# A change to a kernel

A Trainium2 kernel in Tile. Each change is traced through the code before it is run; then its result is given, and at the end why.

## The inputs

The reference program's inputs, by name, type and shape:

~~~text
x: float32 [16, 128, 512]
ctx_512: float32 [16, 128, 128]
L0_ffn_gate_weight: float32 [32, 512]
L0_ffn_e_bias: float32 [32]
L0_ffn_w1: float32 [32, 256, 512]
L0_ffn_w2: float32 [32, 512, 256]
L0_ffn_w3: float32 [32, 256, 512]
L0_ffn_shared_w1: float32 [256, 512]
L0_ffn_shared_w2: float32 [512, 256]
L0_ffn_shared_w3: float32 [256, 512]
~~~

## The kernel

This version passes the check below. Parts that the changes do not touch are left out, as marked.

~~~python
from contextlib import ExitStack, nullcontext
import concourse.bass as bass
import concourse.tile as tile
from concourse import mybir
from concourse.bass import ts
from concourse.masks import make_identity
from concourse._compat import with_exitstack
F32 = mybir.dt.float32
F16 = mybir.dt.float16
I32 = mybir.dt.int32
AF = mybir.ActivationFunctionType
ALU = mybir.AluOpType
AX = mybir.AxisListType
PSUM = bass.MemoryType.PSUM
DRAM = bass.MemoryType.DRAM
P = 128
EPS = 1e-5
HD = 16
G = 4
# ... lines 20 to 24 left out
NW = 3
ROOM = [704, 660, 640, 628, 616, 608, 604, 600, 596, 584, 580, 560, 544, 540, 540, 536]
ROOM += [528, 520, 512, 512, 508, 500, 496, 492, 488, 480, 480, 472, 464, 460, 448, 440]
CAPS = (
    [704, 672] + [640] * 3 + [608] * 6 + [576] + [544] * 6 + [512] * 7 + [480] * 5 + [448] * 2
)
ORDER = [18, 0, 11, 1, 29, 2, 3, 4]
ORDER += [r for k in range(6) for r in (5 + k, 12 + k)]
ORDER += [*range(19, 29), 30, 31]
# ... lines 34 to 37 left out
def tile_xattn_moe(
    ctx: ExitStack,
# ... lines 40 to 52 left out
):
    nc = tc.nc
    B, S, D = x.shape
    E, _, ND, I = w1.shape
    NI = I // P
    KV = D // HD // G
    NT = B
    NTB = NT // 4
    TB = 512
    GE = E // NG
    begins = [sum(CAPS[r] for r in ORDER[:k]) for k in range(E + 1)]
    begin_of = {r: begins[k] for k, r in enumerate(ORDER)}
    NS = begins[E] // P
    const = ctx.enter_context(tc.tile_pool(name="const", bufs=1))
    x_only = ctx.enter_context(ExitStack())
    xpool = x_only.enter_context(tc.tile_pool(name="xp", bufs=1, side="right"))
    xtp = ctx.enter_context(tc.tile_pool(name="xt", bufs=1))
    xnp = ctx.enter_context(tc.tile_pool(name="xnp", bufs=3))
# ... lines 71 to 78 stand in the diff
        nc.vector.bn_stats(st, xs[b])
        nc.vector.bn_aggr(mv[:, norm[b], :], st)
    def layernorm_rstd(first, n, eng=nc.vector):
        ve = xnp.tile([P, B], F32, tag="ve", name="ve")[:, 0:n]
        eng.tensor_scalar(ve, mv[:, first : first + n, 1], EPS, None, ALU.add)
        r = xnp.tile([P, B], I32, tag="r", name="r")[:, 0:n]
        eng.tensor_scalar(
            r, ve.bitcast(I32), -0.5, float(0x5F1FFFF9), ALU.mult, ALU.add
# ... lines 87 to 89 left out
        to = rstd[:, first : first + n]
        c1, c2 = 0.703952253, 0.703952253 * 2.38924456
        if eng is nc.vector:
            z = xnp.tile([P, B], F32, tag="z", name="z")[:, 0:n]
            eng.scalar_tensor_tensor(h, r, -c1, r, ALU.mult, ALU.mult)
# ... lines 95 to 99 left out
            eng.scalar_tensor_tensor(to, h, 1.875, r, ALU.add, ALU.mult)
        else:
# ... lines 102 to 104 left out
            eng.tensor_scalar(h, h, -c1, c2, ALU.mult, ALU.add)
# ... lines 106 to 111 left out
            eng.tensor_tensor(to, h, r, ALU.mult)
    def normalized(out, of, b, norm, eng=nc.vector):
        n = norm[b]
        eng.tensor_scalar(out, of, mv[:, n, 0:1], rstd[:, n : n + 1], ALU.subtract, ALU.mult)
    def normalized_T(b, dst, ps_tr):
        xn = xnp.tile([P, D], F32, tag="xn2", name="xn", bufs=4)
        normalized(xn, xs[b], b, FIRST)
        tr = ps_tr.tile([P, ND, P], F32, tag="tr", name="tr")
        for k in range(ND):
            nc.tensor.transpose(tr[:, k, :], xn[:, ts(k, P)], ident)
# ... lines 122 to 128 stand in the diff
    FIRST = [*range(12), *range(15, 18), 21]
    SECOND = [*range(12, 15), *range(18, 21), *range(22, 2 * B)]
    logits = const.tile([P, NT, E], F32, name="logits")
    gw = const.tile([P, ND, E], F32, name="gw")
    eb = const.tile([P, E], F32, name="eb")
    sup = const.tile([P, 2, ND, I], F32, name="sup")
    sdn = const.tile([P, NI, D], F32, name="sdn")
    rows = dram.tile([NT * P, D + E], F32, name="rows")
    not_small = const.tile([1, 1], I32, name="not_small")
    token = const.tile([P, NS], I32, name="token")
# ... lines 139 to 143 left out
    def iota(shape, pattern, mult, dtype, name, base=0):
        i = ints.tile(shape, I32, tag="i", name="i")
        nc.gpsimd.iota(i, pattern, base=base, channel_multiplier=mult)
        f = rc.tile(shape, dtype, name=name)
        nc.gpsimd.tensor_copy(f, i)
        return f
    def fixed(shape, dtype, name, value):
        t = rc.tile(shape, dtype, name=name)
# ... lines 152 to 160 left out
    in_order = ctx.enter_context(ExitStack())
    in_order.enter_context(tc.manual_schedule(engines=ORDERED))
# ... lines 163 to 167 left out
    ints = ctx.enter_context(tc.tile_pool(name="ints", bufs=2))
    slot_r = iota([P, P], [[1, P]], 0, F16, "slot_r")
    slice_q = iota([P, NS], [[1, NS]], 0, F16, "slice_q")
# ... lines 171 to 176 left out
    before = fixed([P, P], F16, "before", 0.0)
# ... lines 178 to 187 left out
    def gate_rows(b, eng):
        xn = xnp.tile([P, D], F32, tag="xn2", name="xn2", bufs=4)
        normalized(xn, xs[b], b, SECOND, eng)
        nc.sync.dma_start(rows[ts(b, P), 0:D], xn)
        xn2[b] = xn
    def gate_turn(b, tr, copy=nc.scalar.copy):
        xn = xn2.pop(b)
        for k in range(ND):
            nc.tensor.transpose(tr[:, k, :], xn[:, ts(k, P)], ident)
        copy(xnT[b // 4][:, :, ts(b % 4, P)], tr)
    def gate_logits(b, ps_lg):
        cols = ts(b % 4, P)
        lg = ps_lg.tile([P, 2 * P], F32, tag="lg", name="lg")[:, 0:E]
        for k in range(ND):
            nc.tensor.matmul(
                lg,
                lhsT=xnT[b // 4][:, k, cols],
                rhs=gw[:, k, :],
                start=(k == 0),
# ... lines 207 to 213 stand in the diff
        for w, acc in ((0, g), (1, u)):
            for d in range(ND):
                nc.tensor.matmul(
                    acc,
                    lhsT=sup[:, w, d, ts(i, P)],
                    rhs=xnT[k][:, d, :],
                    start=(d == 0),
                    stop=(d == ND - 1),
                )
                if d == ND - 1 and w == 0:
                    later.append(lambda: nc.scalar.activation(sl, g, AF.Silu))
                if d == ND - 1 and w == 1:
                    products.append(
                        lambda: nc.vector.tensor_tensor(acts[k][:, i, :], sl, u, ALU.mult)
                    )
                yield
    HP = 2 * HD
    NJ = KV // 2
    quarter = [slice(4 * k, 4 * k + 4) for k in range(NTB)]
    def attention_small():
        with ExitStack() as ph:
            kpool = ph.enter_context(tc.tile_pool(name="kp", bufs=1))
            ap2 = ph.enter_context(tc.tile_pool(name="ap2", bufs=2))
# ... lines 237 to 239 left out
            ps_lg = ph.enter_context(tc.tile_pool(name="ps_lg", bufs=1, space=PSUM))
# ... lines 241 to 252 left out
            for half, eng in enumerate((nc.sync, nc.scalar)):
                rows_of_half = slice(half * P // 2, (half + 1) * P // 2)
# ... lines 255 to 260 left out
            for k in range(1, NTB):
# ... lines 262 to 272 left out
            def keep_warm(n):
                for _ in range(n):
# ... lines 275 to 277 left out
            odd = kpool.tile([P, 2], F32, name="odd")
            for i in range(2):
                nc.vector.tensor_reduce(
                    odd[:, i : i + 1],
# ... lines 282 to 287 left out
            def keys(k, i):
                nc.scalar.activation(
                    kzs[k % 2][:, :, i, :], cTs[:, quarter[k], :], AF.Copy, scale=odd[:, i : i + 1]
# ... lines 291 to 294 left out
            def values_of(k):
                (nc.gpsimd.tensor_copy if k else nc.scalar.copy)(
# ... lines 297 to 299 left out
            kn = kpool.tile([P, NTB, 4 * KV], F32, name="kn")
# ... lines 301 to 313 left out
            def longest_turned():
                kTs.append(ps_lg.tile([P, 2 * P], F32, tag="lg", name="kT")[0:1, 0:P])
                nc.tensor.transpose(kTs[0], km, ident)
            def compare_lengths():
                kmax = kpool.tile([1, 1], F32, name="kmax")
                nc.vector.tensor_reduce(kmax, kTs[0], AX.X, ALU.max)
                nc.vector.tensor_scalar(
                    not_small, kmax, 75.0**2 * HD / D, None, ALU.is_ge
                )
            def rows_of(b):
# ... lines 324 to 333 left out
            rows_of(0)
# ... lines 335 to 337 left out
            H = P // 2
            halves = [slice(h * H, (h + 1) * H) for h in range(2)]
            def transposes(*sets, pool=ps_x, between=()):
                x = pool.tile(
                    [P, 2, 2, 2, P], F32, tag=("x" if pool is ps_x else "sc"), name="x"
                )
                for s, (of, split, _) in enumerate(sets):
                    for k in range(4):
                        for h, rows in enumerate(halves):
                            if split:
                                to = x[:, h, :, s, ts(k, P // 4)]
                                by = ident[rows, rows].rearrange("p (a b) -> p a b", a=2)
                            else:
                                to = x[:, h, k // 2, s, ts(k % 2, H)]
                                by = ident[rows, rows]
                            nc.tensor.matmul(
                                to,
                                lhsT=of[rows, k, :],
# ... lines 356 to 361 left out
                for s, (_, _, then) in enumerate(sets):
# ... lines 363 to 366 left out
            def queries(b):
                xn = xqs.pop(b).rearrange("p g k d -> p g (k d)")
                def then(x):
                    qTs[b] = ap2.tile([P, 2, 2, P], F32, tag="qT", name="qT")
                    (nc.scalar.copy if b > 1 else nc.vector.tensor_copy)(qTs[b], x)
                return xn, False, then
            def scores(b, i):
                scs = [ps_sc.tile([P, 2, TB], F32, tag="sc", name="sc") for _ in range(NJ // 2)]
                qT = qTs[b].rearrange("p h r s -> p (h r s)")
                for j in range(NJ):
                    rows = slice(j * HP, (j + 1) * HP)
# ... lines 378 to 385 left out
                for j, sc in enumerate(scs):
                    p = pp.tile([P, 2, TB], F32, tag="p", name="p")
                    nc.scalar.activation(p, sc, AF.Exp, scale=1.0 / HD**0.5)
                    ps[b, i, 2 * j], ps[b, i, 2 * j + 1] = p[:, 0], p[:, 1]
            def values(b, i):
                oT = ps_oT.tile([P, TB], F32, tag="oT", name="oT")
                for j in range(NJ):
                    nc.tensor.matmul(
                        oT[j * HP : (j + 1) * HP],
                        lhsT=vas[b // 4 % 2][:, b % 4, 2 * j + i, :],
                        rhs=ps.pop((b, i, j)),
# ... lines 397 to 406 left out
            def add(b, i, o, eng=nc.gpsimd):
                ri = ap2.tile([P, NJ, G], F32, tag="ri", name="ri")
                nc.vector.reciprocal(ri, o[:, :, :, HD])
                at = ap2.tile([P, NJ, G, HD], F32, tag="at", name="at")
                nc.vector.tensor_tensor(
                    at,
                    o[:, :, :, 0:HD],
                    ri.unsqueeze(3).to_broadcast([P, NJ, G, HD]),
                    ALU.mult,
                )
                part = xs[b].rearrange("p (j i g d) -> p i j g d", i=2, g=G, d=HD)[:, i]
                eng.tensor_tensor(part, part, at, ALU.add)
            def added(b, i, eng=nc.gpsimd):
                return (
                    oTs.pop((b, i)),
# ... lines 422 to 424 left out
            def turn_of(b, copy=nc.scalar.copy):
                def then(x):
                    copy(
                        xnT[b // 4][:, :, ts(b % 4, P)].rearrange(
# ... lines 429 to 432 left out
                return xn2.pop(b).rearrange("p (k d) -> p k d", d=P), False, then
# ... lines 434 to 439 left out
            def gate_parts(b):
                lgT = ps_lg.tile([P, 2 * P], F32, tag="lg", name="lgT")
                for k in range(ND):
                    nc.tensor.matmul(
                        lgT[k * E : (k + 1) * E],
                        lhsT=gw[:, k, :],
                        rhs=xnT[b // 4][:, k, ts(b % 4 // 2, 2 * P)],
# ... lines 447 to 451 left out
                nc.scalar.copy(parts_of[b], lgT)
            def gate_sums(b, copy=nc.vector.tensor_copy):
                t = parts_of.pop(b)
# ... lines 455 to 459 left out
                copy(logits[:, b : b + 2, :], lg.rearrange("p (b e) -> p b e", e=E))
            items = [(b, i) for b in range(B) for i in range(2)]
            N = len(items)
            head, middle, tail = {}, {}, {}
            def at(where, n, f, *a):
                where.setdefault(n, []).append((f, a))
            for b in (1, 2):
                at(head, 0, layernorm_stats, b, FIRST)
            at(tail, 0, layernorm_rstd, 1, 2)
            at(tail, 0, rows_of, 1)
            at(tail, 1, rows_of, 2)
            for b in (3, 4):
                at(tail, 1, layernorm_stats, b, FIRST)
            at(head, 2, layernorm_rstd, 3, 2, nc.gpsimd)
            at(tail, 2, layernorm_stats, 5, FIRST)
            for b, n in zip(range(6, B), (3, 4, 5, 7, 8, 9, 11, 13, 15, 17)):
                at(middle, n, layernorm_stats, b, FIRST)
            at(head, 5, layernorm_rstd, 5, 3, nc.gpsimd)
# ... lines 478 to 493 left out
            turned, parts, sums = {}, {}, {}
# ... lines 495 to 576 left out
    def attention_general():
        for b in range(B):
            nc.sync.dma_start(xs[b], x[b])
        with ExitStack() as ph:
            ps_tr = ph.enter_context(tc.tile_pool(name="ps_tr", bufs=1, space=PSUM))
            kpool = ph.enter_context(tc.tile_pool(name="kp", bufs=1))
            ap2 = ph.enter_context(tc.tile_pool(name="ap2", bufs=2))
# ... lines 584 to 643 left out
            HK = KV // 2
            def values(b, k):
# ... lines 646 to 657 left out
                if k % HK == HK - 1:
                    of = o.rearrange("p k g e -> p (k g) e")
                    ri = ap2.tile([P, HK * G], F32, tag="ri", name="ri")
                    nc.vector.reciprocal(ri, of[:, :, HD])
                    at = ap2.tile([P, HK * G, HD], F32, tag="at", name="at")
# ... lines 663 to 668 left out
                    half = xs[b][:, ts(k // HK, HK * G * HD)]
# ... lines 670 to 684 left out
        with ExitStack() as ph:
            ps_lg = ph.enter_context(tc.tile_pool(name="ps_lg", bufs=1, space=PSUM))
# ... lines 687 to 695 left out
    def all_weights(comb):
        with tc.tile_pool(name="rt", bufs=1) as rt:
            def new(shape, name):
                return rt.tile(shape, F32, tag=name, name=name)
            sg = new([P, NT, E], "sg")
# ... lines 701 to 705 left out
            NQ = NT * NG
            pair = sf.rearrange("p t (q a r) -> p (t q a) r", a=2, r=2)
            hi = new([P, NQ, 2], "hi")
            lo = new([P, NQ, 2], "lo")
# ... lines 710 to 717 left out
            s1 = new([P, NQ], "s1")
            nc.vector.tensor_tensor(s1, hi[:, :, 0], hi[:, :, 1], ALU.min)
            s2 = new([P, NQ], "s2")
# ... lines 721 to 763 left out
    def rest():
        with ExitStack() as ctx:
# ... lines 766 to 768 left out
            wp = ctx.enter_context(tc.tile_pool(name="wp", bufs=2))
# ... lines 770 to 780 left out
            with tc.tile_pool(name="ps_tr", bufs=2, space=PSUM) as ps_tr:
# ... lines 782 to 786 left out
            def expert_sum(up, dn, e=None):
                for k in range(NTB):
                    a = wp.tile([P, NI, TB], F32, tag="a", name="a")
                    for i in range(NI):
# ... lines 791 to 800 left out
                        sl = wp.tile([P, TB], F32, tag="sl", name="sl")
# ... lines 802 to 874 left out
    def experts(ups, in_order, later, products):
        ctx = ExitStack()
        early = ExitStack()
        flat = out.rearrange("b s d -> (b s) d")
        wp = ctx.enter_context(tc.tile_pool(name="wp", bufs=1))
        wup = [wp.tile([P, 2, ND, I], F32, name=f"wup{r}") for r in range(NW)]
        wdn = [wp.tile([P, NI, D], F32, name=f"wdn{r}") for r in range(NW)]
# ... lines 882 to 910 left out
        last = []
        def load_weights(k, up, down):
            r = k % NW
            with tc.issue_after(last[0]) if last else nullcontext():
                _, (e,) = nc.values_load_multi_w_load_instructions(
                    order[0:1, k : k + 1],
                    engines=[mybir.EngineType.SP],
                    min_val=0,
                    max_val=E - 1,
                    skip_runtime_bounds_check_because="experts' numbers",
                    bass_reorder=False,
                )
            both = [(wup[r][:, 0], w1), (wup[r][:, 1], w3)] if up else []
            if down:
                both.append((wdn[r], w2))
            for dst, src in both:
                dma = nc.sync.dma_start(
                    dst, src[bass.ds(e, 1)].rearrange("o p a b -> (o p) a b")
                )
            last[:] = [dma.ins]
        def bank():
            return ps_gu.tile([P, TB], F32, tag="gu", name="gu")
# ... lines 933 to 939 left out
        def route():
            rt = early.enter_context(tc.tile_pool(name="rt", bufs=1))
            def new(shape, name, dtype=F32, home=None):
                return rt.tile(shape, dtype, tag=home or name, name=name)
            sg = new([P, NT, E], "sg")
# ... lines 945 to 948 left out
            later.clear()
            product, product0, product1 = products
            products.clear()
            sf = new([P, NT, E], "sf")
            nc.vector.tensor_tensor(
                sf, sg, eb.unsqueeze(1).to_broadcast([P, NT, E]), ALU.add
            )
            NQ = NT * NG
            pair = sf.rearrange("p t (q a r) -> p (t q a) r", a=2, r=2)
            hi = new([P, NQ, 2], "hi")
            lo = new([P, NQ, 2], "lo")
            nc.vector.tensor_tensor(
                hi.rearrange("p q a -> p (q a)"), pair[:, :, 0], pair[:, :, 1], ALU.max
            )
            nc.vector.tensor_tensor(
                lo.rearrange("p q a -> p (q a)"), pair[:, :, 0], pair[:, :, 1], ALU.min
            )
            top = new([P, NQ], "top")
            nc.vector.tensor_tensor(top, hi[:, :, 0], hi[:, :, 1], ALU.max)
            s1 = new([P, NQ], "s1")
            nc.vector.tensor_tensor(s1, hi[:, :, 0], hi[:, :, 1], ALU.min)
            s2 = new([P, NQ], "s2")
            nc.vector.tensor_tensor(s2, lo[:, :, 0], lo[:, :, 1], ALU.max)
            nc.vector.tensor_tensor(s1, s1, s2, ALU.max)
            gs = new([P, NT, NG], "gs")
            nc.vector.tensor_tensor(gs.rearrange("p t q -> p (t q)"), top, s1, ALU.add)
# ... lines 975 to 985 left out
            product()
# ... lines 987 to 1025 left out
            nc.vector.tensor_tensor(comb, sel, sg, ALU.mult)
# ... lines 1027 to 1048 left out
            size = new([E, E], "size")
            nc.vector.scalar_tensor_tensor(
                size, count[0:E], float(E), expert[0:E], ALU.mult, ALU.subtract
            )
            less = new([E, E], "less", F16)
            nc.vector.tensor_scalar(less, size, size_p, None, ALU.is_lt)
# ... lines 1055 to 1096 left out
            nc.vector.tensor_scalar(
                more_than, size, size_p, None, ALU.is_gt, ALU.add, accum_out=place_e
# ... lines 1099 to 1106 left out
            nc.vector.tensor_scalar(limit, end_p, float(ROOM[0] - BIG), None, ALU.add)
# ... lines 1108 to 1115 left out
            nc.scalar.copy(logits, rank)
            nc.vector.tensor_copy(owner, owner_p)
            nc.vector.tensor_copy(order, owner[0:1, :])
            for k in range(NW):
                load_weights(k, True, True)
            up_matmuls(9)
            slots = new([P, NT, TOPK], "slots", home="hi")
            for b in range(NT):
                nc.vector.max(slots[:, b, :], key[:, b, :])
            si = new([P, NT, TOPK], "si", I32, home="lo")
# ... lines 1126 to 1129 left out
            sq = new([P, NT, TOPK], "sq", home="s1")
            nc.vector.tensor_copy(sq, qi)
            sr = new([P, NT, TOPK], "sr", F16, home="s2")
            nc.vector.tensor_copy(sr, si)
            def flags():
# ... lines 1135 to 1139 left out
                nc.vector.scalar_tensor_tensor(
                    more, most, float(ROOM[0]), not_small, ALU.is_gt, ALU.max
# ... lines 1142 to 1145 left out
            def weights():
# ... lines 1147 to 1154 left out
                nc.sync.dma_start(rows.rearrange("(t p) d -> p t d", p=P)[:, :, D:], comb)
            return sr, sq, weights, flags
        def shared_down(b):
            y = (ps_y, ps_z)[b % 2].tile([P, D], F32, tag="y", name="y")
            for i in range(NI):
                nc.tensor.matmul(
                    y,
                    lhsT=acts[b // 4][:, i, ts(b % 4, P)],
                    rhs=sdn[:, i, :],
                    start=(i == 0),
                    stop=(i == NI - 1),
                )
            products.append(lambda: add_down(b, y))
# ... lines 1168 to 1173 left out
        for b in range(NT):
            meanwhile = later + held
            held = list(products)
            if b > NT - NTB:
                meanwhile += held
                held.clear()
            later.clear()
            products.clear()
# ... lines 1182 to 1196 left out
            for _ in range(b % 2 if b < NT - NTB else (NT - b) // 2):
                shared_down(next(downs))
# ... lines 1199 to 1202 left out
        for b in downs:
            for f in products:
                f()
            products.clear()
            shared_down(b)
        for f in products:
            f()
        products.clear()
        early.close()
        ps_p = ctx.enter_context(tc.tile_pool(name="ps_p", bufs=6, space=PSUM))
        tp = ctx.enter_context(tc.tile_pool(name="tp", bufs=2))
# ... lines 1214 to 1229 stand in the diff
        def gather(j):
            t = xgs[:, j % NG_BUF, :]
            nc.gpsimd.indirect_dma_start(
                out=t,
                out_offset=None,
                in_=rows[:, :],
                in_offset=bass.IndirectOffsetOnAxis(ap=token[:, j : j + 1], axis=0),
                bounds_check=NT * P - 1,
# ... lines 1238 to 1240 left out
        H = P // 2
        NX = 4
        def turn(js):
            trs = [
                [ps_p.tile([P, 2, ND, H], F32, tag="p", name="trx") for _ in range(2)]
                for _ in range(-(-len(js) // 2))
            ]
            for s, j in enumerate(js):
                for d in range(ND):
                    for h in range(2):
                        rows_of_half = slice(h * H, (h + 1) * H)
                        nc.tensor.matmul(
                            trs[s // 2][h][:, s % 2, d, :],
                            lhsT=xg[j][rows_of_half, ts(d, P)],
                            rhs=ident[rows_of_half, rows_of_half],
                            start=True,
                            stop=True,
                            is_transpose=True,
                            tile_position=(h * H, 0),
                        )
            for s, j in enumerate(js):
                turned(j, [tr[:, s % 2] for tr in trs[s // 2]], nc.scalar.copy)
        def turned(j, tr, copy):
            for n, a, b, col in parts(j):
                for h in range(2):
# ... lines 1266 to 1303 stand in the diff
        def transpose(j):
            nc.vector.transpose(blocks[:, j % NB_BUF, :], xgs[:, j % NG_BUF, 0:D])
            weigh(j)
# ... lines 1307 to 1313 stand in the diff
                own, expert, by, t[:, D:], ALU.is_equal, ALU.mult, accum_out=wt[:, j : j + 1]
            )
            if ks[0] != ks[-1]:
                k = ks[0]
                nc.vector.tensor_tensor(
                    token2[:, k : k + 1], token[:, j : j + 1], outside[:, k : k + 1], ALU.add
                )
        jobs = {}
        now = 0
        def soon(f, after=1):
            jobs.setdefault(now + after, []).append(f)
# ... lines 1325 to 1336 stand in the diff
            if w == 0:
                sl = late.tile([P, 2, M], F32, tag="sg", name="sg", bufs=3)
                sl = banks[2] = sl.rearrange("p a b -> p (a b)")
                soon(lambda: nc.scalar.activation(sl[:, 0:m], acc[:, 0:m], AF.Silu))
            else:
# ... lines 1342 to 1348 stand in the diff
        sums = {}
        def weight_sums(k):
            a11, a12, a21, a22 = (
                wup[k % NW][:, :, d : d + 2, ts(i, P)] for i in range(2) for d in (0, 2)
            )
            s1, s2, s4 = (
                late.tile([P, 2, 2, P], F32, tag=name, name=name) for name in ("s1", "s2", "s4")
            )
            sums[k] = s1, s2, a21, s4
            return [
                lambda o=o, a=a, b=b, op=op: nc.vector.tensor_tensor(o, a, b, op)
                for o, a, b, op in (
                    (s1, a21, a22, ALU.add),
                    (s2, s1, a11, ALU.subtract),
                    (a21, a11, a21, ALU.subtract),
# ... lines 1364 to 1450 stand in the diff
                yield a, a + m
                a += m
        sent = {}
        def send(j, k, a, b):
            ins = nc.gpsimd.indirect_dma_start(
                out=flat,
                out_offset=bass.IndirectOffsetOnAxis(
# ... lines 1458 to 1464 left out
            ).ins
            for of in sent.setdefault(k, []):
                tc.declare_no_dep(ins, of, reason="tokens of one expert")
            for of in sent.get(k - 1, []):
                tc.add_manual_dep(ins, of.name, SYNC, reason="the place before")
            sent[k].append(ins)
        waiting = []
# ... lines 1472 to 1492 stand in the diff
            soon(lambda: evict(j, y))
        def evict(j, y):
            yws[j] = tp.tile([P, D], F32, tag="yw", name="yw", bufs=4)
            nc.scalar.activation(yws[j], y, AF.Copy, scale=wt[:, j : j + 1])
# ... lines 1497 to 1506 stand in the diff
        n_turned = n_gathered = n_down = 0
        def gather_next():
            nonlocal n_gathered
            while n_gathered < NS and (n_gathered < NG_BUF or n_gathered - NG_BUF in weighed):
                gather(n_gathered)
# ... lines 1512 to 1533 stand in the diff
            banks = {}
            for step in range(4):
                up(n, step // 2, step % 2, banks)
                yield
        def tick():
# ... lines 1539 to 1600 stand in the diff
                        break
                    if ready_downs and ready_downs[0][1] <= now:
                        down(ready_downs.pop(0)[0])
                    elif step + 1 < steps:
# ... lines 1605 to 1616 stand in the diff
            if ready_downs and ready_downs[0][1] <= now:
                down(ready_downs.pop(0)[0])
            now += 1
        for args in waiting:
            send(*args)
        in_order.close()
        ctx.close()
    pieces = [(k, i) for k in range(NTB) for i in range(NI)]
    left_over = attention_small()
    experts(pieces[1:], in_order, *left_over)
# ... lines 1627 to 1645 left out
):
# ... lines 1647 to 1649 left out
    def rows_inner(w):
        w = np.asarray(w)
        *lead, rows, k = w.shape
# ... lines 1653 to 1671 left out
    for name, a in ins.items():
        arrays[f"in_{name}_dram"] = a
        args.append(
            nc.dram_tensor(
                f"in_{name}_dram", a.shape, mybir.dt.from_np(a.dtype), kind="ExternalInput"
            ).ap()
        )
    args.append(
        nc.dram_tensor("out_0_dram", ins["x"].shape, F32, kind="ExternalOutput").ap()
# ... lines 1681 to 1685 left out
~~~

## The check

Each version is built for the chip and then run in the instruction-level simulator with its race detector on. The run must end, and the outputs must be finite and agree with the reference within bounds. A version can fail by a data race, a semaphore race, a deadlock, NaN or inf, wrong values, a read of memory that it has not written, or a refusal by the build. The simulator fills memory that was never written with NaN and refuses most reads of bytes that still belong to an earlier tile. Tile gives a tile its slot at its first write; tiles of one tag take their slots in the order in which the code first writes them, while other ready work may be reordered; a deadlock over slots is found when the kernel is built.

## Change 1, to the kernel above

~~~diff
--- before.py
+++ after.py
@@ -71,8 +71,10 @@
     dram = ctx.enter_context(tc.tile_pool(name="dram", bufs=1, space=DRAM))
     ident = const.tile([P, P], F32, name="ident")
     xs = [xpool.tile([P, D], F32, tag=f"x{b}", name=f"x{b}") for b in range(B)]
+    xall = xtp.tile([P, NTB * ND * TB], F32, name="xall")
     xnT = [
-        xtp.tile([P, ND, TB], F32, tag=f"xnT{k}", name=f"xnT{k}") for k in range(NTB)
+        xall[:, k * ND * TB : (k + 1) * ND * TB].rearrange("p (d t) -> p d t", d=ND)
+        for k in range(NTB)
     ]
     def layernorm_stats(b, norm):
         st = xnp.tile([P, 6], F32, tag="st", name="st")
@@ -122,7 +124,7 @@
         nc.scalar.copy(dst, tr)
         return xn
     rc = ctx.enter_context(tc.tile_pool(name="rc", bufs=1))
-    fp = ctx.enter_context(tc.tile_pool(name="fp", bufs=2))
+    fp = x_only.enter_context(tc.tile_pool(name="fp", bufs=2, side="right"))
     sap = ctx.enter_context(tc.tile_pool(name="sap", bufs=1))
     mv = const.tile([P, 2 * B, 2], F32, name="mv")
     rstd = const.tile([P, 2 * B], F32, name="rstd")
@@ -207,7 +209,23 @@
                 stop=(k == ND - 1),
             )
         nc.vector.tensor_copy(logits[:, b, :], lg)
-    acts = [sap.tile([P, NI, TB], F32, name=f"sa{k}") for k in range(NTB)]
+    HM = max(CAPS) // 2
+    HW = 3 * P
+    NH = 5
+    NA = 3
+    aall = sap.tile([P, NA * NI * 2 * HM], F32, name="sa")
+    acts = [
+        aall[:, k * NI * TB : (k + 1) * NI * TB].rearrange("p (i t) -> p i t", i=NI)
+        for k in range(NTB)
+    ]
+    acts_of = [
+        aall[:, r * NI * 2 * HM : (r + 1) * NI * 2 * HM].rearrange("p (i t) -> p i t", i=NI)
+        for r in range(NA)
+    ]
+    half = [
+        xall[:, r * ND * HW : (r + 1) * ND * HW].rearrange("p (d t) -> p d t", d=ND)
+        for r in range(NH)
+    ]
     def shared_up(k, i, bank, later, products):
         g, u = bank(), bank()
         sl = fp.tile([P, TB], F32, tag="ssl", name="ssl")
@@ -1214,16 +1232,22 @@
         pieces = []
         for k in range(E):
             first, end = begins[k], begins[k + 1]
-            if end - first > TB or k in (0, E - 1):
+            middle = first + ROOM[ORDER[k]] // 2
+            if k in (0, E - 1):
                 middle = (first + end + P) // 2 // P * P
-                pieces += [(k, first, middle), (k, middle, end)]
-            else:
-                pieces.append((k, first, end))
+            pieces += [(k, first, middle), (k, middle, end)]
         def parts(j):
             for n, (k, first, end) in enumerate(pieces):
                 a, b = max(first, j * P), min(end, (j + 1) * P)
                 if a < b:
                     yield n, a - j * P, b - j * P, a - first
+        def experts_at(j):
+            for k in range(E):
+                a, b = max(begins[k], j * P), min(begins[k + 1], (j + 1) * P)
+                if a < b:
+                    yield k, a - j * P, b - j * P, a - begins[k]
+        def slices_in(n):
+            return range(pieces[n][1] // P, -(-pieces[n][2] // P))
         xg, yws = {}, {}
         weighed = set()
         wt = wp.tile([P, NS], F32, name="wt")
@@ -1266,38 +1290,43 @@
                     a0, b0 = max(a, h * H), min(b, (h + 1) * H)
                     if a0 < b0:
                         copy(
-                            xnT[n % NTB][:, :, col + a0 - a : col + b0 - a],
+                            half[n % NH][:, :, col + a0 - a : col + b0 - a],
                             tr[h][:, :, a0 - h * H : b0 - h * H],
                         )
             weigh(j)
         Q = P // 4
-        def block_copies(js):
+        def block_copies(n):
             runs = []
             for q in range(4):
-                for j in js:
-                    for n, a, b, col in parts(j):
-                        if a <= q * Q < b:
-                            r, to = j % NB_BUF, col - a
-                            last = runs[-1] if runs else None
-                            if (
-                                last
-                                and last[0] == q
-                                and last[1] == n
-                                and last[2] + last[4] == r
-                                and last[3] + last[4] * P == to
-                            ):
-                                last[4] += 1
-                            else:
-                                runs.append([q, n, r, to, 1])
-            for q, n, r, to, many in runs:
+                for j in slices_in(n):
+                    if j < by_PE:
+                        continue
+                    a, b, col = next((a, b, c) for m, a, b, c in parts(j) if m == n)
+                    lo, hi = max(a, q * Q), min(b, (q + 1) * Q)
+                    if lo >= hi:
+                        continue
+                    r, to = j % NB_BUF, col + lo - a
+                    last = runs[-1] if runs and runs[-1][0] == q else None
+                    if (
+                        hi - lo == Q
+                        and last
+                        and last[4] == Q
+                        and last[1] + last[5] == r
+                        and last[3] + last[5] * P == to
+                    ):
+                        last[5] += 1
+                    else:
+                        runs.append([q, r, lo - q * Q, to, hi - lo, 1])
+            for q, r, lo, to, size, many in runs:
                 for c in range(4):
                     of = blocks[q * Q : (q + 1) * Q, r : r + many, :]
-                    of = of.rearrange("p s (k c j) -> p s k c j", c=4, j=Q)[:, :, :, c, :]
-                    dst = xnT[n % NTB][c * Q : (c + 1) * Q]
-                    at = min(max(to, 0), TB - many * P)
+                    of = of.rearrange("p s (k c j) -> p s k c j", c=4, j=Q)
+                    of = of[:, :, :, c, lo : lo + size]
+                    dst = half[n % NH][c * Q : (c + 1) * Q]
+                    at = max(0, min(to, HW - many * P))
                     dst = dst[:, :, at : at + many * P]
                     dst = dst.rearrange("p k (s t) -> p s k t", t=P)
-                    dst = dst[:, :, :, to + q * Q - at : to + (q + 1) * Q - at]
+                    dst = dst[:, :, :, to - at : to - at + size]
                     on_ACT = c != q or q % 2 == 0
                     copy = nc.scalar.copy if on_ACT else nc.vector.tensor_copy
                     yield on_ACT, 1 + many, lambda dst=dst, of=of, copy=copy: copy(dst, of)
@@ -1307,7 +1336,7 @@
         def weigh(j):
             t = xg.pop(j)
             weighed.add(j)
-            ks = [pieces[n][0] for n, *_ in parts(j)]
+            ks = [k for k, *_ in experts_at(j)]
             by = owner[:, ks[0] : ks[0] + 1] if ks[0] == ks[-1] else owner2[:, ks[0] : ks[0] + 1]
             own = tp.tile([P, E], F32, tag="own", name="own")
             nc.vector.scalar_tensor_tensor(
@@ -1325,12 +1354,13 @@
         def up(n, i, w, banks):
             k, first, end = pieces[n]
             m = min(end, begins[k] + ROOM[ORDER[k]]) - first
+            act = acts_of[k % NA][:, :, first - begins[k] : first - begins[k] + m]
             acc = banks[w] = ps_p.tile([P, TB], F32, tag="p", name="gu")
             for d in range(ND):
                 nc.tensor.matmul(
                     acc[:, 0:m],
                     lhsT=wup[k % NW][:, w, d, ts(i, P)],
-                    rhs=xnT[n % NTB][:, d, 0:m],
+                    rhs=half[n % NH][:, d, 0:m],
                     start=(d == 0),
                     stop=(d == ND - 1),
                 )
@@ -1342,7 +1372,7 @@
                 sl = banks[2]
                 soon(
                     lambda: nc.vector.tensor_tensor(
-                        acts[n % NTB][:, i, 0:m], sl[:, 0:m], acc[:, 0:m], ALU.mult
+                        act[:, i, :], sl[:, 0:m], acc[:, 0:m], ALU.mult
                     )
                 )
         M = TB // 2
@@ -1364,87 +1394,112 @@
                     (s4, a12, s2, ALU.subtract),
                 )
             ]
-        def width(n):
-            k, first, end = pieces[n]
-            return min(end, begins[k] + ROOM[ORDER[k]]) - first
-        def halves_of(n):
-            h = width(n) // 2
-            t = xnT[n % NTB]
-            return [t[:, d : d + 2, c * h : (c + 1) * h] for d in (0, 2) for c in range(2)]
+        def halves_of(k):
+            h = ROOM[ORDER[k]] // 2
+            return [
+                half[n % NH][:, d : d + 2, 0:h] for d in (0, 2) for n in (2 * k, 2 * k + 1)
+            ]
         tsums = {}
-        def token_sums(n):
-            h = width(n) // 2
-            b11, b12, b21, b22 = halves_of(n)
+        def token_sums(k):
+            b11, b12, b21, b22 = halves_of(k)
+            h = ROOM[ORDER[k]] // 2
             t1, t2, t4 = (
-                late.tile([P, 2, M], F32, tag=name, name=name)[:, :, 0:h]
+                late.tile([P, 2, HM], F32, tag=name, name=name)[:, :, 0:h]
                 for name in ("t1", "t2", "t4")
             )
-            tsums[n] = t1, t2, b12, t4
+            tsums[k] = t1, t2, b12, t4
             for out_, a, b in ((t1, b12, b11), (t2, b22, t1), (b12, b22, b12), (t4, b21, t2)):
                 yield lambda o=out_, a=a, b=b: nc.vector.tensor_tensor(o, a, b, ALU.subtract)
-        def product(acc, w, x, h, first=True):
-            for i in range(2):
+        def product(acc, w, x, first=True):
+            h = x.shape[-1]
+            outs = range(w.shape[1])
+            for i in outs:
                 for d in range(2):
                     nc.tensor.matmul(
                         acc[:, i, 0:h],
                         lhsT=w[:, i, d, :],
                         rhs=x[:, d, :],
                         start=(first and i == d == 0),
-                        stop=(i == d == 1),
+                        stop=(i == outs[-1] and d == 1),
                         skip_group_check=not first,
                     )
-        def seven(n):
-            k = pieces[n][0]
-            h = width(n) // 2
+        def add(out_, a, b):
+            soon(lambda: nc.vector.tensor_tensor(out_, a, b, ALU.add))
+        def seven(k):
+            h = ROOM[ORDER[k]] // 2
+            act = acts_of[k % NA]
             a11, a12, _, a22 = (
                 wup[k % NW][:, :, d : d + 2, ts(i, P)] for i in range(2) for d in (0, 2)
             )
             s1, s2, s3, s4 = sums[k]
-            b11, _, b21, b22 = halves_of(n)
-            t1, t2, t3, t4 = tsums.pop(n)
-            def bank():
-                return ps_p.tile([P, 2, M], F32, tag="p", name="p")
-            def kept(name, bufs=2):
-                return late.tile([P, 2, M], F32, tag=name, name=name, bufs=bufs)[:, :, 0:h]
-            def add(out_, a, b):
-                soon(lambda: nc.vector.tensor_tensor(out_, a, b, ALU.add))
-            def gated(of, to, after):
-                sl = late.tile([P, 2, M], F32, tag="sg", name="sg", bufs=3)
-                if len(of.shape) == 4:
-                    sl, g, u = sl[:, :, 0:h], of[:, :, 0], of[:, :, 1]
+            b11, _, b21, b22 = halves_of(k)
+            t1, t2, t3, t4 = tsums.pop(k)
+            both = 2 * h <= TB
+            size = M if both else HM
+            def new(name, n, size, bufs=2):
+                t = late.tile([P, 4 * M if name == "z" else TB], F32, tag=name, name=name, bufs=bufs)
+                return t[:, 0 : n * size].rearrange("p (n t) -> p n t", n=n)[:, :, 0:h]
+            def silu(to, of, after):
+                soon(lambda: nc.scalar.activation(to, of, AF.Silu), after)
+            def times(to, a, b, after):
+                soon(lambda: nc.vector.tensor_tensor(to, a, b, ALU.mult), after)
+            act0, act1 = act[:, 0, 0:h], act[:, 1, 0:h]
+            act2 = act[:, :, h : 2 * h]
+            for w in (slice(0, 2),) if both else (slice(0, 1), slice(1, 2)):
+                many = w.stop - w.start
+                def bank():
+                    p = ps_p.tile([P, TB], F32, tag="p", name="p")
+                    return p[:, 0 : many * size].rearrange("p (n t) -> p n t", n=many)[:, :, 0:h]
+                pa, p1 = bank(), new("p1", many, size, 1)
+                product(pa, a11[:, w], b11)
+                soon(lambda p1=p1, pa=pa: nc.scalar.copy(p1, pa))
+                yield
+                pb, u2 = bank(), new("u2", many, size)
+                product(pb, s2[:, w], t2)
+                add(u2, p1, pb)
+                yield
+                pc = bank()
+                z = new("z", 2 * many, size)
+                z0, z1 = z[:, 0:many], z[:, many : 2 * many]
+                product(pc, s1[:, w], t1)
+                add(z1, u2, pc)
+                yield
+                pd = bank()
+                product(pd, s3[:, w], t3)
+                add(z1, z1, pd)
+                yield
+                product(pa, a12[:, w], b21, first=False)
+                if both:
+                    sl = new("sg", 1, TB, 3)[:, 0]
+                    silu(sl, pa[:, 0], 1)
+                    times(act0, sl, pa[:, 1], 2)
+                elif w.start == 0:
+                    silu(act0, pa[:, 0], 1)
                 else:
-                    sl, g, u = sl[:, 0, 0:h], of[:, 0], of[:, 1]
-                soon(lambda: nc.scalar.activation(sl, g, AF.Silu), after)
-                soon(lambda: nc.vector.tensor_tensor(to, sl, u, ALU.mult), after + 1)
-            act = acts[n % NTB]
-            pa, p1 = bank(), kept("p1", 1)
-            product(pa, a11, b11, h)
-            soon(lambda: nc.scalar.copy(p1, pa[:, :, 0:h]))
-            yield
-            pb, u2 = bank(), kept("u2")
-            product(pb, s2, t2, h)
-            add(u2, p1, pb[:, :, 0:h])
-            yield
-            pc = bank()
-            z = late.tile([P, 2, 2, M], F32, tag="z", name="z")[:, :, :, 0:h]
-            product(pc, s1, t1, h)
-            add(z[:, 1], u2, pc[:, :, 0:h])
-            yield
-            pd = bank()
-            product(pd, s3, t3, h)
-            add(z[:, 1], z[:, 1], pd[:, :, 0:h])
-            yield
-            product(pa, a12, b21, h, first=False)
-            gated(pa[:, :, 0:h], act[:, 0, 0:h], 1)
-            yield
-            product(pc, s4, b22, h, first=False)
-            add(z[:, 0], u2, pc[:, :, 0:h])
-            gated(z, act[:, :, h : 2 * h], 2)
-            yield
-            product(pd, a22, t4, h, first=False)
-            add(u2, u2, pd[:, :, 0:h])
-            gated(u2, act[:, 1, 0:h], 2)
-            yield
+                    times(act0, act0, pa[:, 0], 1)
+                yield
+                product(pc, s4[:, w], b22, first=False)
+                add(z0, u2, pc)
+                if both:
+                    sl = new("sg", 2, M, 3)
+                    silu(sl, z[:, 0::2], 2)
+                    times(act2, sl, z[:, 1::2], 3)
+                elif w.start == 0:
+                    silu(act2, z, 2)
+                else:
+                    times(act2, act2, z, 2)
+                yield
+                product(pd, a22[:, w], t4, first=False)
+                add(u2, u2, pd)
+                if both:
+                    sl = new("sg", 1, TB, 3)[:, 0]
+                    silu(sl, u2[:, 0], 2)
+                    times(act1, sl, u2[:, 1], 3)
+                elif w.start == 0:
+                    silu(act1, u2[:, 0], 2)
+                else:
+                    times(act1, act1, u2[:, 0], 2)
+                yield
         def columns(a, b):
             m = next(m for m in (P, P // 2, P // 4) if a % m == b % m == 0)
             while a < b:
@@ -1472,21 +1527,21 @@
         def down(j):
             y = (ps_y, ps_z)[j % 2].tile([P, D], F32, tag="y", name="y")
             groups = [
-                (n, c0, c1, col + c0 - a)
-                for n, a, b, col in parts(j)
+                (k, c0, c1, col + c0 - a)
+                for k, a, b, col in experts_at(j)
                 for c0, c1 in columns(a, b)
             ]
             for i in range(NI):
-                for n, c0, c1, col in groups:
+                for k, c0, c1, col in groups:
                     nc.tensor.matmul(
                         y[c0:c1, :],
-                        lhsT=acts[n % NTB][:, i, col : col + c1 - c0],
-                        rhs=wdn[pieces[n][0] % NW][:, i, :],
+                        lhsT=acts_of[k % NA][:, i, col : col + c1 - c0],
+                        rhs=wdn[k % NW][:, i, :],
                         start=(i == 0),
                         stop=(i == NI - 1),
                         **({} if c1 - c0 == P else dict(tile_position=(0, c0))),
                     )
-            ks = sorted({pieces[n][0] for n, *_ in parts(j)})
+            ks = [k for k, *_ in experts_at(j)]
             if len(ks) > 1 or (j + 1) * P == begins[ks[0] + 1]:
                 if ks[0] + NW < E:
                     load_weights(ks[0] + NW, False, True)
@@ -1497,10 +1552,7 @@
             for args in waiting:
                 send(*args)
             waiting.clear()
-            rows_of = {}
-            for n, a, b, _ in parts(j):
-                k = pieces[n][0]
-                rows_of[k] = (rows_of.get(k, (a,))[0], b)
+            rows_of = {k: (a, b) for k, a, b, _ in experts_at(j)}
             ks = sorted(rows_of)
             send(j, ks[0], *rows_of[ks[0]])
             waiting.extend((j, k, *rows_of[k]) for k in ks[1:])
@@ -1512,22 +1564,22 @@
                 n_gathered += 1
         def turn_next(n):
             nonlocal n_turned
-            js = range(n_turned, min(n_turned + n, NS))
+            js = range(n_turned, min(n_turned + n, by_PE))
             gather_next()
             turn(js)
             n_turned += len(js)
-        def slices_of(n):
-            end = pieces[n][2]
-            return -(-end // P), end // P
-        turn_next(slices_of(0)[0])
+        def last_slice(n):
+            return -(-pieces[n][2] // P)
+        NB_BUF = 9
+        by_PE = last_slice(3)
+        blocks = tp.tile([P, NB_BUF, D], F32, name="blocks", bufs=1)
+        turn_next(last_slice(0))
         shared_down(last_down)
         for f in products:
             f()
         x_only.close()
         late = ctx.enter_context(tc.tile_pool(name="late", bufs=2, side="right"))
-        NB_BUF = 10
-        KEPT = 1
-        blocks = late.tile([P, NB_BUF, D], F32, name="blocks", bufs=1)
+        KEPT = 2
         def fast(k):
             return 0 < k < E - 1
         def direct(n):
@@ -1539,62 +1591,67 @@
             nonlocal now
             for f in jobs.pop(now, []):
                 f()
-        n_copied = n_turned
         ready_downs = []
+        last_piece = len(pieces) - 1
+        n_copied = 4
         for n in range(len(pieces)):
             k = pieces[n][0]
-            steps = 7 if fast(k) else 4
-            ending = n + 1 == len(pieces) or pieces[n + 1][0] > k
-            last_piece = len(pieces) - 1
-            if n:
-                lag = 3 if fast(pieces[n - 1][0]) else 0
-                whole = slices_of(n - 1)[1]
-                ready_downs += [(j, now + lag) for j in range(n_down, whole)]
-                n_down = whole
-            many = max(len(ready_downs) - KEPT, 0) if n < last_piece - 1 else 0
-            planned = [(2 * i + 1) * steps // (2 * many) for i in range(many)]
-            by_PE = range(0)
-            if n == 0:
-                by_PE = range(n_turned, slices_of(1)[0])
-                n_copied = n_turned = slices_of(1)[0]
+            odd = n % 2
+            if not odd:
+                of_k = None
+            if fast(k):
+                if not odd:
+                    of_k = seven(k)
+                steps = 7 if ROOM[ORDER[k]] > TB else 3 if odd else 4
+            else:
+                of_k = direct(n)
+                steps = 4
             on_DVE, on_ACT = [], []
-            if ending and fast(k + 1):
+            if not odd and fast(k + 1):
                 on_DVE += [(4, f) for f in weight_sums(k + 1)]
-            if n < last_piece and fast(pieces[n + 1][0]):
-                on_DVE += [(3, f) for f in token_sums(n + 1)]
-            turning = [
-                (5, lambda j=j: transpose(j))
-                for j in range(n_turned, slices_of(min(n + 3, last_piece))[0])
-            ]
-            n_turned = max(n_turned, slices_of(min(n + 3, last_piece))[0])
-            to_copy = range(n_copied, slices_of(min(n + 2, last_piece))[0])
-            n_copied = to_copy.stop
-            assert n_turned - to_copy.start <= NB_BUF
-            copying = list(block_copies(to_copy))
-            if n == 0:
-                on_DVE += turning[: len(to_copy)]
-                del turning[: len(to_copy)]
+            to_turn = last_slice(min(n + 4, last_piece)) if n else 0
+            turning = [(5, lambda j=j: transpose(j)) for j in range(n_turned, to_turn)]
+            n_turned = max(n_turned, to_turn)
+            copying = []
+            while n_copied <= min(n + 3, last_piece):
+                copying += block_copies(n_copied)
+                n_copied += 1
             on_ACT += [(c, f) for a, c, f in copying if a]
             on_DVE += [(c, f) for a, c, f in copying if not a]
+            if odd and fast(k + 1):
+                on_DVE += [(4, f) for f in token_sums(k + 1)]
             on_DVE += turning
+            new_downs = []
+            if not odd and k:
+                lag = 3 if fast(k - 1) else 0
+                whole = begins[k] // P
+                new_downs = [(j, now + lag) for j in range(n_down, whole)]
+                n_down = whole
+            if k == E - 1 and odd:
+                whole = pieces[n][1] // P
+                new_downs = [(j, now) for j in range(n_down, whole)]
+                n_down = whole
+            ready_downs += new_downs
+            many = max(len(ready_downs) - KEPT, 0)
+            many = many if odd else -(-many // 2)
+            planned = [(2 * i + 1) * steps // (2 * many) for i in range(many)]
             dues = [1.0 + 1.5 * planned.count(step) for step in range(steps)]
             done = 0.0
             sides = [(side, sum(c for c, _ in side)) for side in (on_DVE, on_ACT)]
             lefts = [total for _, total in sides]
-            for step, _ in enumerate(seven(n) if fast(k) else direct(n)):
+            for step in range(steps):
+                next(of_k)
                 tick()
                 done += dues[step]
-                if step == 1 and by_PE:
-                    turn(by_PE)
+                if n < 2 and n_turned < by_PE:
+                    turn_next(2)
                 for i, (side, total) in enumerate(sides):
                     due = done / sum(dues)
-                    if n == 0:
-                        due = max(0.0, 2 * due - 1) if i else min(1.0, 2 * due)
                     while side and lefts[i] > total * (1 - due) + 0.01:
                         c, f = side.pop(0)
                         f()
                         lefts[i] -= c
-                if n >= last_piece - 1:
+                if k == E - 1:
                     planned += [step] * 2
                 for _ in range(planned.count(step)):
                     if n == last_piece and len(ready_downs) == 1:
@@ -1605,12 +1662,11 @@
                         planned.append(step + 1)
                 gather_next()
                 now += 1
-            for side, _ in sides:
-                for _, f in side:
-                    f()
-                side.clear()
-            if ending and k + NW < E:
-                load_weights(k + NW, True, False)
+            assert not on_DVE and not on_ACT
+            if odd:
+                assert next(of_k, None) is None
+                if k + NW < E:
+                    load_weights(k + NW, True, False)
         ready_downs += [(j, 0) for j in range(n_down, NS)]
         while jobs or ready_downs:
             tick()
~~~

### Trace

1. Hunks in order.
 - `xnT` becomes views of one tile `xall`. `fp` moves to the right side, under `x_only`.
 - `aall` backs both `acts` and `acts_of` (NA=3). `half` gives NH=5 views of `xall`, each HW=384 columns wide.
 - `pieces` now has two entries per expert; `experts_at` and `slices_in` are new.
 - `turned` and `block_copies` write `half[n % NH]`, and `block_copies` skips `j < by_PE`.
 - `weigh`, `up`, `down` and `evict` use `experts_at` or `acts_of`.
 - `token_sums`, `product` and `seven` now work per expert, on tags t1, t2, t4, p1, u2, z, sg and PSUM tag "p".
 - `blocks` moves to `tp` with NB_BUF=9; KEPT=2.
 - The main loop has new pacing, `to_turn`, `n_copied = 4`, and loses the `NB_BUF` assert.

2. Numbers. The code fits E=32, ND=4, NI=2, B=16. `CAPS` sums to 17664, so NS=138. `ORDER` starts 18, 0, 11, 1, so `begins` is 0, 512, 1216, 1792, 2464. Pieces 0 to 5 are (0,256), (256,512), (512,864), (864,1216), (1216,1496), (1496,1792). The last two are (17216,17408) and (17408,17664).

3. Sizes of the views. `xall` has 4·4·512 = 8192 columns and `half` needs 5·4·384 = 7680. The widest piece is 352, below 384. `aall` has 3·2·704 = 4224 columns and `acts` uses 4096 of them, so both sets of views fit.

4. Does `down` read act columns that nothing wrote? It reads CAPS columns while `up` and `seven` write ROOM columns. Only columns 4096 to 4223 were not filled by the shared expert: slot 2, i=1, t ≥ 576. Expert 2 reads t < 576, and 3520+576 = 4096 exactly. Expert 5 (ROOM 640) then writes past it, and experts 8 and 14 read t < 608. These reads are all of written bytes.

5. Act slot reuse: expert k overwrites slot k−3. The whole slices before `begins[k-1]` are queued at expert k−1, and at most about KEPT=2 remain after it; those belong to k−2 or its border. Expert k−3 has been read by then.

6. Does `down` come before the act write? The last step of `seven` at time T schedules `times` at T+3 at the latest. The next even piece starts at T+1 and lag 3 gives T+4, so the write is emitted first.

7. `seven`. With ROOM ≤ 512, `both` holds and there are 7 yields, matched by 4+3 steps. Otherwise there are 14, matched by 7+7. A bank holds 2·256 or one 352-column region, within 512 fp32. In the paired case only i=d=0 has start, so the second column range finds its bits cleared and overwrites, as the Trainium skill's PSUM page describes for disjoint columns. The later `first=False` products add where the bits are set. z holds 4·256 or 2·352, within 1024.

8. PSUM tag "p", 6 slots: pa, pb, pc, pd of w=0, then pa and pb of w=1, fill six. The seventh, pc at the tenth step, can take pb's slot of w=0, whose reader was emitted at the third step. No cycle appears.

9. SBUF space. On the right, `late` loses `blocks` (20480 bytes) and gains 3·2·768 = 4608 bytes in t1, t2, t4. On the left: +18432 for `blocks`, +512 for `aall`, −4096 for the one visible `fp` tag. The late phase comes out 1024 bytes smaller. Other `rt` lines are left out.

10. `half` reuse: piece n+3 lands on the buffer of piece n−2. At an even n that is the previous expert's first half; at an odd n, the previous expert's second half. Both have been consumed in program order.

11. `blocks` ring: the pieces being copied and the next ones turned span at most 704 columns, about 7 slices, below 9. So overwriting a slice too early does not happen. The remaining question is whether each slice is written before its copy.

12. Steady state: at piece n, transposes reach `last_slice(n+4)` and copies reach piece n+3. Piece n+3 was therefore turned at trip n−1, before its copy. The first trips need running by hand.
 - Before the loop: `by_PE = last_slice(3)` = ceil(1216/128) = 10. `turn_next(last_slice(0))` sets `n_turned` to 2.
 - n=0: `to_turn = ... if n else 0` gives 0, so no DVE transposes. `n_copied=4` against min(3, …) gives no copies. Four steps of `turn_next(2)` take `n_turned` from 2 to 10. All PE turning ends here.
 - n=1: `to_turn = last_slice(5)` = 1792/128 = 14, so `turning` covers slices 10 to 13. `while n_copied <= 4` adds `block_copies(4)`.

13. `block_copies(4)`: `slices_in(4)` is range(9, 12). Slice 9 is skipped by `j < by_PE`; 10 and 11 are not. They read `blocks` slots 10%9=1 and 11%9=2. Who wrote those slots? Only `transpose(j)` writes `blocks`, and trip 0 emitted none. PE turning writes `half` directly, and stopped at slice 9.

14. Could the same trip emit the transposes first? `on_DVE` takes the DVE copies, then `token_sums(1)`, then `on_DVE += turning`, so the transposes come last. `on_ACT` holds only copies and is paced from step 0, where due is already positive, so an ACT copy is emitted at once. The old code put `turning[: len(to_copy)]` ahead for its first trip; that line was removed. The read precedes the first write in program order, and dependencies follow that order, so no wait can repair it.

15. n=2 copies piece 5, slices 11 to 13, turned at n=1. Only piece 4 is hit.

16. Weighing. Step 13 is certain on every schedule: the first copies out of `blocks` read a tile with no earlier write, and a tile without a first write has no slot. The forecast is a read of unwritten memory. A build refusal of the same read, or NaN downstream, is the less likely form.

Verdict before the run: it reads memory that it has not written, or goes out of bounds (chance of passing: 10 in 100).

### Result

The version read memory that it had not written, or went out of bounds.

~~~text
RuntimeError: Attempt to read data for sbuf tensor blocks_2931 (id: 464) accessed memory that's potentially conflicting with
  - hq_2843 (line 865, id: 457)
  - hr_2868 (line 864, id: 459)
~~~

## Trying a fix

Steps 12 to 14 found this fault. The refused read of `blocks_2931` (id 464) is the first copy from `block_copies(4)`, before any `transpose(j)` has written the ring, so its bytes still count as those of `hq_2843` (line 865, id 457) and `hr_2868` (line 864, id 459).

~~~diff
--- before.py
+++ after.py
@@ -1595,4 +1595,5 @@
         last_piece = len(pieces) - 1
         n_copied = 4
+        n_blocks = by_PE
         for n in range(len(pieces)):
             k = pieces[n][0]
@@ -1610,7 +1611,7 @@
             if not odd and fast(k + 1):
                 on_DVE += [(4, f) for f in weight_sums(k + 1)]
-            to_turn = last_slice(min(n + 4, last_piece)) if n else 0
-            turning = [(5, lambda j=j: transpose(j)) for j in range(n_turned, to_turn)]
-            n_turned = max(n_turned, to_turn)
+            to_turn = last_slice(min(n + 4, last_piece))
+            turning = [(5, lambda j=j: transpose(j)) for j in range(n_blocks, to_turn)]
+            n_blocks = max(n_blocks, to_turn)
             copying = []
             while n_copied <= min(n + 3, last_piece):
~~~

Trip 0 now transposes slices 10 and 11, and its closing assert makes both land before trip 1 copies piece 4. `n_blocks` keeps them apart from the PE count, which still runs from 2 to 10. Trip 1 adds 12 and 13. Slice 10 comes at step 2, after six slices are weighed, so its gather needs `NG_BUF` of at least 5, which is left out but likely larger. A later fault, hidden so far, is the main risk. Chance of passing: 77 in 100.

The patched version passed the check.

The run confirms that writing slices 10 and 11 in trip 0 removes the refused read, and shows no second fault; the patched version was not run on a chip. The patch cures the fault and keeps the whole change. It only moves two transposes one trip earlier, with their own counter `n_blocks`. The closing assert does not make them land: the pacing empties the lists, since `due` is 1 at the last step, and the assert only checks it. Six slices are weighed at the last `gather_next` before the transpose of slice 10, and eight at the transpose itself; the bound of 5 follows from the six. That `NG_BUF` is likely larger than 5 was a guess at a left-out line; the pass bears out only that it suffices here.

## Why change 1 failed

The rule comes from the check: most reads of bytes still owned by an earlier tile are refused, these copies among them, so the first copy out of each `blocks` slot needs its transpose emitted before it.

The earlier kernel protected its first trip with `on_DVE += turning[: len(to_copy)]` and the skewed `due`, which held the ACT copies back.

By the code a chip would be harmed as well: leftover bytes would enter `half[4]` as tokens (not run).

The trace in hindsight. Steps 12 to 14 decided it, and their counts hold.

One clause misapplied to `blocks`, in step 16: "a tile without a first write has no slot". `blocks` does get written, later, by `transpose(j)`, and the message shows the read reaching the simulator with an address.

Step 5 rested on an estimate, "at most about KEPT=2 remain"; step 9 left the other `rt` lines open. The patched version keeps the act slots, PSUM tag, views and pools of steps 3 to 11 and passes, which settles them for this check's build and its run in the simulator.

To carry over. When a pipelined loop's prologue is rewritten so that one engine fills the first slices and another the rest, run the first trips by hand and check that the first ring slice read has its writer emitted earlier, on every work list that reads it.
